# A change to a kernel

A Trainium2 kernel in raw Bass. Each change is traced through the code before it is run; then its result is given, and at the end why.

## The inputs

From the reference program:

~~~python
kernel_name = 'mk_vit_tower_cls_d1_tok_img4096_r4_efc593'
~~~

The reference program's inputs, by name, type and shape:

~~~text
x: float32 [64, 128, 64, 2]
cls_tok: float32 [1, 1, 1024]
L0_tok_log_dt: float32 [128]
L0_tok_B: float32 [128, 64, 2]
L0_tok_inv_A_real: float32 [128, 64]
L0_tok_A_imag: float32 [128, 64]
L0_attn_w_down: float32 [128, 1024]
L0_attn_b_down: float32 [128]
L0_attn_w_up: float32 [1024, 128]
L0_attn_b_up: float32 [1024]
L0_attn_gate1: float32 []
L0_attn_hy_in_w: float32 [552, 128]
L0_attn_hy_conv_w: float32 [288, 1, 7]
L0_attn_hy_conv_b: float32 [288]
L0_attn_hy_dt_bias: float32 [4]
L0_attn_hy_A_log: float32 [4]
L0_attn_hy_D: float32 [4]
L0_attn_hy_fcD_w: float32 [4, 256]
L0_attn_hy_norm_w: float32 [256]
L0_attn_hy_out_w: float32 [128, 256]
L0_ffn_base_W: float32 [1024, 1024]
L0_ffn_base_b: float32 [1024]
L0_ffn_router_W: float32 [15, 1024]
L0_ffn_router_b: float32 [15]
L0_ffn_A: float32 [8, 16, 1024]
L0_ffn_B: float32 [8, 1024, 16]
L0_ffn_expert_map: int32 [15]
~~~

## The kernel

This version passes the check below. Parts that the changes do not touch are left out, as marked.

~~~python
from contextlib import ExitStack
import numpy as np
import concourse.bass as bass
from concourse import mybir
F32 = mybir.dt.float32
F32R = mybir.dt.float32r
I32 = mybir.dt.int32
ALU = mybir.AluOpType
ACT = mybir.ActivationFunctionType
AX = mybir.AxisListType
P = 128
PI = float(np.pi)
# ... lines 13 to 17 left out
class Step:
    def __init__(self, sem, per, unit=1):
        self.sem, self.per, self.unit = sem, per, unit
    def after(self, eng, n, j=None):
        if isinstance(n, int) and n < 0:
# ... lines 23 to 25 left out
def build(nc, x, cls_tok, log_dt, tok_B, inv_A_real, A_imag, w_down, b_down, w_up, b_up, gate1, in_w,
# ... lines 27 to 29 left out
    DM, HID = w_down.shape
    KC = HID // P
# ... lines 32 to 38 left out
    FW = HID + P + NR + 1
    HALF = HID // 2
    BCP = 48
    BIAS_ROWS, BIAS_LO = 64, 32
    TILES = pairs + 1
    CLS = pairs
    with ExitStack() as keep:
# ... lines 46 to 52 left out
        wu_hi = sb("wu_hi", [P, HID], F32R)
        wu_lo = sb("wu_lo", [P, HID], F32R)
        lb_hi = sb("lb_hi", [P, HID], F32R)
        lb_lo = sb("lb_lo", [P, HID], F32R)
# ... lines 57 to 67 left out
        up_bias = sb("up_bias", [P, HID], F32R)
        base_bias = sb("base_bias", [P, HID], F32R)
# ... lines 70 to 86 left out
        T = sb("T", [P, 2, HID])
        HB = sb("HB", [P, 2, HID])
# ... lines 89 to 93 left out
        with ExitStack() as tmp:
            def ts(name, shape, dt=F32):
                return sb(name, shape, dt, tmp)
            stage = [T[:, 0, :], T[:, 1, :], HB[:, 0, :], HB[:, 1, :], ts("st4", [P, HID])[:, :], ts("st5", [P, HID])[:, :]]
# ... lines 98 to 112 left out
            bias_s = ts("bias_s", [BIAS_ROWS, 2, HID])
# ... lines 114 to 165 left out
            for n, (kind, o) in enumerate(pieces):
                rows = NR if kind == "r" else P
                for g in range(2):
                    ks = slice(4 * g, 4 * g + 4)
                    src = [stage[n % NS][0:rows, (4 * g + k) * P:(4 * g + k + 1) * P] for k in range(4)]
                    if kind in "wAr":
                        at = {"w": o * P, "A": HID, "r": HID + P}[kind]
# ... lines 173 to 185 left out
            def _(sp):
                def small(dst, src):
                    sp.dma_start(dst, src).then_inc(s_small, 16)
                sp.dma_start(ldt[:, :], log_dt.unsqueeze(0).broadcast_to([P, NHT])).then_inc(s_first, 16)
                sp.dma_start(ai_s[:, :], A_imag).then_inc(s_first, 16)
                sp.dma_start(ar_s[:, :], inv_A_real).then_inc(s_first, 16)
                sp.dma_start(b_s[:, :, :], tok_B).then_inc(s_first, 16)
# ... lines 193 to 202 left out
                small(bias_s[:, 0, :], b_up.unsqueeze(0).broadcast_to([BIAS_ROWS, HID]))
                small(bias_s[:, 1, :], base_b.unsqueeze(0).broadcast_to([BIAS_ROWS, HID]))
# ... lines 205 to 211 left out
                sp.wait_ge(s_zero, 3)
# ... lines 213 to 216 left out
                for c in range(CHUNKS):
                    sp.wait_ge(s_tab, 2 * c + 2)
                    sp.wait_ge(s_vals, 4 * c + 4)
                    sp.dma_start(tables[c * HCH // 2:(c + 1) * HCH // 2].rearrange("t f b k -> f t b k"),
                                 tab[:, c % 2, :, :].rearrange("f (t b) k -> f t b k", b=2)).then_inc(s_kept[c % 2], 16)
                for k in range(2):
                    sp.wait_ge(s_kept[k], 16 * CHUNKS // 2)
            @block.gpsimd
            def _(pool):
# ... lines 226 to 254 left out
                for k, row in enumerate((0, BIAS_LO)):
                    pool.memset(row_sel[row:row + 1, :].bitcast(F32), 1.0).then_inc(s_sel, 1)
# ... lines 257 to 523 left out
        T2 = sb("T2", [P, HID])
        XM = sb("XM", [P, P])
        carried = nc.dram_tensor("carried", (TILES, P, HID + P), F32, kind="Internal").ap()
        H0 = sb("H0", [P, HID])
# ... lines 528 to 570 left out
        VE2 = sb("VE2", [P, 1])
        RS2 = sb("RS2", [P, 1])
        XHI = sb("XHI", [P, 2, KC, P], F32R)
        XLO = sb("XLO", [P, 2, KC, P], F32R)
        LG = sb("LG", [P, NR])
        NM = sb("NM", [P, 1])
        EL = sb("EL", [P, NR])
        SE = sb("SE", [P, 1])
        RE = sb("RE", [P, 1])
        P8 = sb("P8", [P, 8])
        PQ = sb("PQ", [P, NR])
        PW = sb("PW", [P, NE, NR])
        WE = sb("WE", [P, NE])
        HW = sb("HW", [P, P])
        bO = banks[0:2]
        bR = banks[2]
        bK = banks[3]
        bT = banks[4]
        bX, bY, bZ = banks[5], banks[6], banks[7]
        FC0 = 4 * CS + 16
        NCONV, NDT, NSM = 2 * (TAPS - 1), 13, 8
        per = dict(cls_in=(1, 16), xswap=1, xt=1, xtc=1, wr=1, wi=2, wsum=1, v1=1, v2=1, vsum=1,
                   km=2, hev=4, st1=4, rs1=1, sd1=1, nm1=1, xh1=1, tt=1, tr1=2, xte=2, down=1, gelu=1,
                   pin=3, xms=1, conv0=4, conv=NCONV, cbm=TAPS - 1, cbc=TAPS - 1, dtc=NDT, asp=2, edt=1, xs=3, sz=1, trx=1, gram=1, xse=1,
                   rf=2, rb=2, seg=1, ex=1, g4=2, dd=1, nf=1, nb=1, ns=1, mm=1, xd=1, yy=1, y1=1, yz=1, sq=2,
                   ms=1, rs=1, yn=2, tyn=1, yte=1, outp=1, u2=1, gt=1, gth=1, gtl=1,
                   fetched=(2, 16), upb=(1, 16), baseb=(1, 16), up=2, h1=2, st2=4, rs2=1, nm2=1, xh2=1, tr2=2, xhi=2, xlo=2,
                   rt=1, sm=NSM, se=1, hw=1, trh=1, hwe=1, hwl=1, o=2, fin=2)
        S = {}
        for n, c in per.items():
            c, unit = c if isinstance(c, tuple) else (c, 1)
            S[n] = Step(sem(n), c, unit)
        x_in = [sem("x_in_even"), sem("x_in_odd")]
        stored = [sem("stored_even"), sem("stored_odd")]
        carry = [sem("carry_even"), sem("carry_odd")]
        def wait_x(eng, i, p):
            eng.wait_ge(x_in[p], (i - p) * 24 + 48)
        def wait_carry(eng, t, p):
            if not (isinstance(t, int) and t < 0):
                eng.wait_ge(carry[p], (t - p) * 16 + 32)
        def wait_stored(eng, t, p):
            if not (isinstance(t, int) and t < 0):
                eng.wait_ge(stored[p], (t - p) * 16 + 32)
        def inc(ins, name):
            ins.then_inc(S[name].sem, S[name].unit)
        def wait(eng, n, **at):
            for name, j in at.items():
                S[name].after(eng, n, j)
        def apart(eng):
            eng.nop(nofuse=True)
        def active(i, lag, count):
            return (not isinstance(i, int)) or 0 <= i - lag < count
        def v3(ap, b):
            return ap.rearrange("p (a b) -> p a b", b=b)
        def decays(d, part):
            return AS[:, part, d, :, :].bitcast(F32).rearrange("p a h -> p (a h)").unsqueeze(2) \
                .broadcast_to([P, 2 * NH, CS])
        LOOP_FROM, LOOP_TO, LAST = 8, CLS - 2, TILES + 5
        assert CLS % 2 == 0 and LOOP_TO > LOOP_FROM
        def iterations(eng, body):
            for i in range(LOOP_FROM):
                body(i, i % 2)
            with nc.Fori(LOOP_FROM, LOOP_TO, 2, engines=[eng.engine], hint_back_edge=eng in (nc.vector, nc.scalar)) as m:
                for u in range(2):
                    body(m + u, u)
            for i in range(LOOP_TO, LAST):
                body(i, i % 2)
        with nc.Block() as block:
            @block.sync
            def _(sp):
                def body(i, p):
                    if isinstance(i, int) and i == 0:
                        load_x(0, 0)
                    if active(i, -1, CLS + 1) and not (isinstance(i, int) and i + 1 >= CLS):
                        load_x(i + 1, 1 - p)
                    if isinstance(i, int) and i == CLS:
                        wait(sp, i - 2, xh1=1)
                        wait_carry(sp, i - 2, p)
                        sp.dma_start(T[:, p, :], cls_tok[0].broadcast_to([P, HID])).then_inc(S["cls_in"].sem, 16)
                    if active(i, 5, TILES):
# ... lines 651 to 657 stand in the diff
                        apart(sp)
                        inc(sp.dma_start(T2[:, :], src[:, 0:HID]), "fetched")
                        inc(sp.dma_start(XM[:, :], src[:, HID:HID + P]), "fetched")
                    if active(i, 0, TILES):
                        dst = at(carried, i)
                        wait(sp, i, gelu=1)
                        apart(sp)
                        sp.dma_start(dst[:, HID:HID + P], U[:, p, 0, :]).then_inc(carry[p], 16)
                        wait(sp, i, tt=1)
                        apart(sp)
                        sp.dma_start(dst[:, 0:HID], T[:, p, :]).then_inc(carry[p], 16)
                def at(dram, t):
                    return dram[t] if isinstance(t, int) else dram[bass.ds(t, 1)].rearrange("a f k -> (a f) k")
                def load_x(t, p):
                    wait(sp, t - 2, xt=1, xswap=1, v1=1, wr=1, v2=1, wi=2)
                    apart(sp)
                    tb = tables[t] if isinstance(t, int) else tables[bass.ds(t, 1)].rearrange("a f b k -> (a f) b k")
                    sp.dma_start(TB[:, p, :, :], tb).then_inc(x_in[p], 16)
                    for b in range(2):
                        h = t * 2 + b
                        src = x[:, h, :, :].rearrange("c n r -> c (n r)") if isinstance(t, int) \
                            else x[:, bass.ds(h, 1), :, :].rearrange("c a n r -> c (a n r)")
                        sp.dma_start(XI[CS * b:CS * (b + 1), p, :], src).then_inc(x_in[p], 16)
                def store(t, p):
                    wait(sp, t, fin=2)
                    apart(sp)
                    if isinstance(t, int) and t == CLS:
                        sp.dma_start(out[:, 0, :], HB[0:CS, p, :]).then_inc(stored[p], 16)
                        return
                    for b in range(2):
                        row = t * 2 + b + 1
                        dst = out[:, row, :] if isinstance(t, int) else out[:, bass.ds(row, 1), :].rearrange("c a d -> c (a d)")
                        sp.dma_start(dst, HB[CS * b:CS * (b + 1), p, :]).then_inc(stored[p], 16)
                iterations(sp, body)
                sp.wait_ge(stored[0], 16 * (CLS + 1))
                sp.wait_ge(stored[1], 16 * CLS)
            @block.gpsimd
# ... lines 695 to 700 stand in the diff
                        if A:
                            wait_x(pool, i, p)
                            wait(pool, i - 1, xt=1)
                            apart(pool)
                            xi = XI[:, p, :].rearrange("p (n r) -> p n r", r=2)
                            inc(pool.tensor_copy(XSW[:, :, :], xi[:, :, ::-1]), "xswap")
                    def kernel_q():
                        if A:
                            wait_x(pool, i, p)
                            wait(pool, i - 1, vsum=1)
                            inc(pool.tensor_tensor(V2[:, :, :, :], TB[:, p, :, TQ].unsqueeze(2).broadcast_to([P, 2, 16, 16]),
                                                   TB[:, p, :, TJI].unsqueeze(3).broadcast_to([P, 2, 16, 16]), ALU.mult), "v2")
                    def shift_imag():
                        if A:
                            wait(pool, i, xtc=1)
                            wait(pool, i - 1, wsum=1)
                            inc(pool.tensor_tensor(WI[:, :, :, :], XTC[:, 1, :, :].unsqueeze(2).broadcast_to([P, 2, 3, CS]),
                                                   TB[:, p, :, TSI].unsqueeze(3).broadcast_to([P, 2, 3, CS]), ALU.mult), "wi")
                    def shift_none():
                        if A:
                            wait(pool, i, xtc=1)
                            wait(pool, i - 1, km=2)
                            apart(pool)
                            inc(pool.tensor_copy(W[:, :, 0, :], XTC[:, 0, :, :]), "wi")
                    def gram_back():
                        if G:
                            wait(pool, r, g4=2)
                            wait(pool, r - 1, ns=1)
                            dtB = SP16["dt"][:, 1, :, :].unsqueeze(3).broadcast_to([P, 2, NH, CS])
                            inc(pool.tensor_tensor(NB[:, :, :].rearrange("p (a h) t -> p a h t", a=2),
                                                   GB[:, :, :].unsqueeze(2).broadcast_to([P, 2, NH, CS]), dtB, ALU.mult), "nb")
                    def skip():
                        if G:
                            wait(pool, r, xse=1, dd=1)
                            wait(pool, r - 1, yn=2, tyn=1)
                            inc(pool.tensor_tensor(XD[:, :, :], v3(XS[:, :], HD),
                                                   DD[:, :].unsqueeze(2).broadcast_to([P, 2 * NH, HD]), ALU.mult), "xd")
                    def root_y():
                        if G:
                            wait(pool, r, ms=1)
                            wait(pool, r - 1, yn=2)
                            inc(pool.tensor_tensor(RS[:, :], MS[:, :], half_neg[:, :], ALU.pow), "rs")
                    def root_1():
                        if A1:
                            wait(pool, i, st1=4)
                            wait(pool, i - 1, xh1=1, sd1=1)
                            inc(pool.tensor_tensor(RS1[:, :], VE1[:, :], half_neg[:, 0:1], ALU.pow), "rs1")
                    def deviation_1():
                        if A1:
                            wait(pool, i, rs1=1)
                            wait(pool, i - 1, tt=1)
                            apart(pool)
                            inc(pool.tensor_scalar(SD1[:, :], RS1[:, :], 1.0, 1.0, ALU.mult, ALU.add), "sd1")
                    def carry_h():
                        if A1:
                            wait(pool, i, sd1=1, nm1=1, xh1=1)
# ... lines 757 to 766 stand in the diff
                            apart(pool)
                            inc(pool.dma_start(HB[:, 1 - p, :], base_b.unsqueeze(0).broadcast_to([P, HID]),
                                               accum_op=ALU.add), "baseb")
                    def root_2():
                        if D:
                            wait(pool, td, st2=4)
                            wait(pool, td - 1, xh2=1)
                            inc(pool.tensor_tensor(RS2[:, :], VE2[:, :], half_neg[:, 0:1], ALU.pow), "rs2")
                    def decays_back(part):
                        if H:
                            wait(pool, q, asp=2)
                            wait(pool, r, seg=1)
                            inc(pool.tensor_tensor(RB[:, part, :, :], m_gt[:, :].unsqueeze(1).broadcast_to([P, 2 * NH, CS]),
                                                   decays(1, part), ALU.mult), "rb")
                    def add_bc(s):
                        if H:
                            wait(pool, q, cbm=s)
                            if s > 1:
                                wait(pool, q, cbc=s - 1)
                            inc(pool.tensor_tensor(CB[:, :, s:CS], CB[:, :, s:CS], CM[:, s % 3, :, 0:CS - s], ALU.add), "cbc")
                    bias_base()
                    bias_up()
                    swap()
                    kernel_q()
                    gram_back()
                    shift_imag()
                    shift_none()
                    skip()
                    root_y()
                    root_1()
                    add_bc(1)
                    deviation_1()
                    add_bc(2)
                    add_bc(3)
                    add_bc(4)
                    root_2()
                    add_bc(5)
                    decays_back(0)
                    add_bc(6)
                    decays_back(1)
                    carry_h()
                iterations(pool, body)
            @block.scalar
            def _(act):
                def copy(dst, src, name, scale=1.0):
                    inc(act.activation(dst, src, ACT.Copy, scale=scale), name)
                def body(i, p):
                    A, A1 = active(i, 0, CLS), active(i, 0, TILES)
                    D, E = active(i, 4, TILES), active(i, 5, TILES)
                    H, G = active(i, 1, TILES + 2), active(i, 2, TILES + 2)
                    q, r, td, te = i - 1, i - 2, i - 4, i - 5
                    def conv_first(c):
                        if H:
                            wait(act, q, pin=1 if c < 2 else 2)
                            wait(act, q - 1, trx=1, gram=1)
                            if c < 2:
                                src = bX[:, :].rearrange("p (c g t) -> p c g t", c=2, g=4)[:, c]
                                inc(act.activation(CX[:, c], src, ACT.Identity, bias=cb[:, c:c + 1],
                                                   scale=cw[:, c, TAPS - 1:TAPS]), "conv0")
                            else:
                                src = bY[0:BCP, 0:256].rearrange("p (g t) -> p g t", g=4)
                                inc(act.activation(CB[:, :, :], src, ACT.Identity, bias=cbb[:, 0:1],
                                                   scale=cwb[:, TAPS - 1:TAPS]), "conv0")
                    def keep_bc():
                        if H:
                            wait(act, q, pin=2)
                            wait(act, q - 1, cbm=TAPS - 1)
                            copy(CR[:, :, :], bY[0:BCP, 0:256].rearrange("p (g t) -> p g t", g=4), "conv0")
                    def scale_bc(s):
                        if H:
                            wait(act, q, conv0=4)
                            if s > 3:
                                wait(act, q, cbc=s - 3)
                            else:
                                wait(act, q - 1, cbc=TAPS - 1)
                            k = TAPS - 1 - s
                            copy(CM[:, s % 3, :, 0:CS], CR[:, :, :], "cbm", scale=cwb[:, k:k + 1])
                    def norm_y(a):
                        if G:
                            wait(act, r, rs=1)
                            ya = v3(XD[:, :, :].rearrange("p a b -> p (a b)"), 256)[:, a, :]
                            inc(act.activation(ya, ya, ACT.Copy, scale=RS[:, a:a + 1]), "yn")
                    def norm_1():
# ... lines 850 to 853 left out
                    def norm_2():
                        if D:
                            wait(act, td, nm2=1, rs2=1, h1=2)
                            inc(act.activation(T2[:, :], HB[:, p, :], ACT.Identity, bias=NM2[:, 0:1], scale=RS2[:, 0:1]), "xh2")
                    def gated_hi():
                        if D:
                            wait(act, td, gt=1)
                            wait(act, td - 1, up=2)
# ... lines 862 to 882 left out
                    def exp_router():
                        if E:
                            wait(act, te, sm=2)
                            wait(act, te - 1, sm=NSM)
# ... lines 887 to 900 left out
                    def keep_w():
                        if E:
                            wait(act, te, trh=1)
                            wait(act, te - 1, o=2)
# ... lines 905 to 930 left out
                    def split_hi(g):
                        if D:
                            wait(act, td, tr2=g + 1)
                            wait(act, td - 2, o=2)
# ... lines 935 to 980 left out
            def _(dve):
                TT, TS, STT = dve.tensor_tensor, dve.tensor_scalar, dve.scalar_tensor_tensor
                def body(i, p):
                    A, A1 = active(i, 0, CLS), active(i, 0, TILES)
                    D, E = active(i, 4, TILES), active(i, 5, TILES)
                    H, G = active(i, 1, TILES + 2), active(i, 2, TILES + 2)
                    q, r, td, te = i - 1, i - 2, i - 4, i - 5
# ... lines 988 to 1097 left out
                        if G:
                            wait(dve, r, sq=2)
                            wait(dve, r - 1, rs=1)
                            inc(TS(MS[:, :], SSQ[:, :], 1.0 / DIN, EPS, ALU.mult, ALU.add), "ms")
                    def gated_lo():
                        if D:
                            wait(dve, td, gth=1)
                            inc(TT(GTS[:, 1, :], GT[:, :], GTS[:, 0, :].bitcast(F32), ALU.subtract), "gtl")
                    def weighted_lo():
                        if E:
                            wait(dve, te, hwe=1)
                            inc(STT(HWS[:, 1, :], bR[:, 256:384], 2.0, HWS[:, 0, :].bitcast(F32), ALU.mult, ALU.subtract), "hwl")
                    def layer_out():
                        if G:
                            wait(dve, r, outp=1)
                            wait(dve, r - 1, pin=3)
                            inc(dve.tensor_copy(U[:, p, 1, :], bY[:, 0:P]), "u2")
                    def router(j):
                        if not E:
                            return
                        if j:
                            wait(dve, te, sm=j)
                        if j == 0:
                            wait(dve, te, rt=1)
                            wait(dve, te - 1, se=1)
                            inc(TT(LG[:, :], bR[:, P:P + NR], rbias[:, :], ALU.add), "sm")
                        elif j == 1:
                            wait(dve, te - 1, se=1)
                            inc(dve.tensor_reduce(NM[:, :], LG[:, :], AX.X, ALU.max, negate=True), "sm")
                        elif j == 2:
                            wait(dve, te, se=1)
                            inc(dve.reciprocal(RE[:, :], SE[:, :]), "sm")
                        elif j == 3:
                            apart(dve)
                            inc(dve.max(P8[:, :], EL[:, :]), "sm")
                        elif j == 4:
                            apart(dve)
                            inc(dve.match_replace(PQ[:, :], P8[:, :], EL[:, :], 0.0), "sm")
                        elif j == 5:
                            inc(TT(PQ[:, :], EL[:, :], PQ[:, :], ALU.subtract), "sm")
                        elif j == 6:
                            inc(TT(PW[:, :, :], onehot[:, :, :], PQ[:, :].unsqueeze(1).broadcast_to([P, NE, NR]),
                                   ALU.mult), "sm")
                        elif j == 7:
                            inc(dve.tensor_reduce(WE[:, :], PW[:, :, :], AX.X, ALU.add), "sm")
                        elif j == 8:
                            wait(dve, te - 1, trh=1)
                            inc(STT(HW[:, :].rearrange("p (e r) -> p e r", e=NE), bR[:, 0:P].rearrange("p (e r) -> p e r", e=NE),
                                    RE[:, 0:1], WE[:, :].unsqueeze(2).broadcast_to([P, NE, RK]), ALU.mult, ALU.mult), "hw")
                    def stats_1(j):
                        if not A1:
                            return
                        if j < 2:
                            if isinstance(i, int) and i == CLS:
                                dve.wait_ge(S["cls_in"].sem, 16)
                            else:
                                wait(dve, i, hev=4)
                            inc(dve.bn_stats(ST1[:, j, :], T[:, p, HALF * j:HALF * (j + 1)]), "st1")
                        elif j == 2:
                            wait(dve, i, st1=2)
                            wait(dve, i - 1, nm1=1)
                            apart(dve)
                            inc(dve.bn_aggr(MV1[:, :], ST1[:, :, :].rearrange("p a b -> p (a b)")), "st1")
                        else:
                            wait(dve, i, st1=3)
                            inc(TS(VE1[:, :], MV1[:, 1:2], EPS, None, ALU.add), "st1")
                    def shift_1():
                        if A1:
                            wait(dve, i, rs1=1)
                            wait(dve, i - 1, xh1=1, tt=1)
                            inc(STT(NM1[:, :], MV1[:, 0:1], -1.0, RS1[:, 0:1], ALU.mult, ALU.mult), "nm1")
                    def gated_a():
                        if D:
                            wait(dve, td, fetched=2)
                            inc(TS(XM[:, :], XM[:, :], al1[:, 0:1], None, ALU.mult), "xms")
                    def gated_b():
                        if D:
                            wait(dve, td, xms=1)
                            wait(dve, r, outp=1)
                            wait(dve, td - 1, gth=1, gtl=1)
# ... lines 1178 to 1184 stand in the diff
                    def stats_2(j):
                        if not D:
                            return
                        if j < 2:
                            wait(dve, td, h1=j + 1)
                            inc(dve.bn_stats(ST2[:, j, :], HB[:, p, HALF * j:HALF * (j + 1)]), "st2")
                        elif j == 2:
                            wait(dve, td, st2=2)
                            apart(dve)
                            inc(dve.bn_aggr(MV2[:, :], ST2[:, :, :].rearrange("p a b -> p (a b)")), "st2")
                        else:
                            wait(dve, td, st2=3)
                            inc(TS(VE2[:, :], MV2[:, 1:2], EPS, None, ALU.add), "st2")
                    def shift_2():
                        if D:
                            wait(dve, td, rs2=1)
                            wait(dve, td - 1, xh2=1)
                            inc(STT(NM2[:, :], MV2[:, 0:1], -1.0, RS2[:, 0:1], ALU.mult, ALU.mult), "nm2")
                    def split_lo(g):
                        if D:
                            wait(dve, td, xhi=g + 1)
                            wait(dve, td - 2, o=2)
                            ks = slice(4 * g, 4 * g + 4)
                            inc(TT(XLO[:, p, ks, :], v3(bT[:, :], P), XHI[:, p, ks, :].bitcast(F32), ALU.subtract), "xlo")
                    def decays_forth(part):
                        if H:
                            wait(dve, q, asp=part + 1)
                            wait(dve, r, seg=1)
                            inc(TT(RF[:, part, :, :], m_lt[:, :].unsqueeze(1).broadcast_to([P, 2 * NH, CS]),
                                   decays(0, part), ALU.mult), "rf")
                    def split_decays(part):
                        if H:
                            if part == 0:
                                wait(dve, q, dtc=NDT)
                                wait(dve, r, rb=2, rf=2)
                                inc(dve.tensor_copy(AS[:, 0], SP16["aa"][:, :, :, :]), "asp")
                            else:
                                wait(dve, q, asp=1)
                                inc(TT(AS[:, 1], SP16["aa"][:, :, :, :], AS[:, 0].bitcast(F32), ALU.subtract), "asp")
                    def final(h):
                        if E:
                            wait(dve, te, o=h + 1, baseb=1)
                            c = slice(HALF * h, HALF * (h + 1))
                            inc(TT(HB[:, 1 - p, c], bO[h][:, :], HB[:, 1 - p, c], ALU.add), "fin")
                    kernel_p()
                    gram(0)
                    gram(1)
                    kernel_sum()
                    gram_forth()
                    gram_sum()
                    mix_matrix()
                    shift_real()
                    skip_scale()
                    shift_sum()
                    add_skip()
                    times_z()
                    mean_square()
                    conv(1, 0)
                    conv(1, 1)
                    conv(2, 0)
                    conv(2, 1)
                    conv(3, 0)
                    conv(3, 1)
                    stats_1(0)
                    gated_a()
                    router(0)
                    stats_1(1)
                    router(1)
                    layer_out()
                    gated_b()
                    stats_1(2)
                    conv(4, 0)
                    router(2)
                    gated_lo()
                    stats_1(3)
                    router(3)
                    conv(4, 1)
                    conv(5, 0)
                    router(4)
                    router(5)
# ... lines 1265 to 1302 left out
            def _(pe):
                mm, tr = pe.matmul, pe.transpose
                def body(i, p):
                    A, A1 = active(i, 0, CLS), active(i, 0, TILES)
                    D, E = active(i, 4, TILES), active(i, 5, TILES)
                    H, G = active(i, 1, TILES + 2), active(i, 2, TILES + 2)
                    q, r, td, te = i - 1, i - 2, i - 4, i - 5
# ... lines 1310 to 1316 left out
                    def route(a, b):
                        if E:
                            if a == 0:
                                wait(pe, te, xlo=2)
                                wait(pe, te - 1, hwl=1)
                            ins = ffn(HID, FW, bR, range(a, b), last=KC - 1)
                            if b == KC:
                                inc(ins, "rt")
                    def bases(h, a, b):
                        if E:
                            if a == 0:
                                wait(pe, te, xlo=2)
                                wait(pe, te - 1, fin=h + 1)
                            ffn(HALF * h, HALF * (h + 1), bO[h], range(a, b))
                    def turn_h():
                        if E:
                            wait(pe, te, hw=1)
                            inc(tr(bR[:, 256:256 + P], HW[:, :], ident[:, :]), "trh")
                    def lora(h):
                        if E:
                            wait(pe, te, hwl=1)
# ... lines 1338 to 1341 left out
                    def up(h):
                        if D:
                            if h == 0:
                                wait(pe, td, gtl=1)
                                bT_free(UP)
                            else:
                                wait(pe, td, h1=1)
# ... lines 1349 to 1351 left out
                            inc(mm(bT[:, :], GTS[:, 0, :], wu_lo[:, c], start=False, stop=True), "up")
                    def turn_d(g):
                        if D:
                            if g == 0:
                                wait(pe, td, xh2=1)
                                bT_free(TURN_D)
                            else:
                                wait(pe, td, xlo=1)
                            for k in range(4):
                                ins = tr(bT[:, P * k:P * (k + 1)], T2[:, (4 * g + k) * P:(4 * g + k + 1) * P], ident[:, :])
# ... lines 1362 to 1372 left out
                    def bT_free(user):
                        if user == TURN_D:
                            wait(pe, min(i, CLS) if isinstance(i, int) else i, xte=2)
                            wait(pe, td, h1=2)
                        elif user == TURN_A:
                            if D:
                                wait(pe, td, h1=2)
                            wait(pe, td - 1, xlo=2)
                        else:
                            wait(pe, td - 1, xlo=2)
                            wait(pe, min(i - 1, CLS) if isinstance(i, int) else i - 1, xte=2)
# ... lines 1384 to 1415 left out
                    def project_bc():
                        if H:
                            wait(pe, min(q, TILES - 1) if isinstance(i, int) else q, gelu=1)
                            wait(pe, r, u2=1)
                            wait(pe, td, gt=1)
# ... lines 1421 to 1431 left out
                    def u_ready():
                        wait(pe, min(q, TILES - 1) if isinstance(i, int) else q, gelu=1)
# ... lines 1434 to 1519 left out
                    up(0)
                    bases(1, 3, 4)
                    bases(0, 6, 7)
                    up(1)
# ... lines 1524 to 1561 left out
~~~

## The check

Each version is built for the chip and then run in the instruction-level simulator with its race detector on. The run must end, and the outputs must be finite and agree with the reference within bounds. A version can fail by a data race, a semaphore race, a deadlock, NaN or inf, wrong values, a read of memory that it has not written, or a refusal by the build. The simulator fills memory that was never written with NaN and refuses most reads of bytes that still belong to an earlier tile.

## Change 1, to the kernel above

~~~diff
--- before.py
+++ after.py
@@ -651,7 +651,7 @@
                         store(i - 5, 1 - p)
                     if active(i, 3, TILES):
                         src = at(carried, i - 3)
-                        wait_carry(sp, i - 3, 1 - p)
+                        wait(sp, i - 3, upb=1)
                         wait(sp, i - 4, tr2=2)
                         apart(sp)
                         wait(sp, i - 4, gt=1)
@@ -695,6 +695,7 @@
             def _(pool):
                 def body(i, p):
                     A, A1, D, E = active(i, 0, CLS), active(i, 0, TILES), active(i, 4, TILES), active(i, 5, TILES)
+                    B = active(i, 2, TILES)
                     H, G = active(i, 1, TILES + 2), active(i, 2, TILES + 2)
                     q, r, td, te = i - 1, i - 2, i - 4, i - 5
                     def swap():
@@ -757,10 +758,14 @@
                             apart(pool)
                             inc(pool.tensor_scalar(T[:, p, :], T[:, p, :], SD1[:, 0:1], NM1[:, 0:1], ALU.mult, ALU.add), "tt")
                     def bias_up():
-                        if D:
-                            wait(pool, td, fetched=2)
+                        if B:
+                            t = i - 2
+                            wait_carry(pool, t, p)
+                            wait(pool, t - 1, upb=1)
                             apart(pool)
-                            inc(pool.dma_start(T2[:, :], b_up.unsqueeze(0).broadcast_to([P, HID]), accum_op=ALU.add), "upb")
+                            row = carried[t] if isinstance(t, int) else carried[bass.ds(t, 1)].rearrange("a f k -> (a f) k")
+                            inc(pool.dma_start(row[:, 0:HID], b_up.unsqueeze(0).broadcast_to([P, HID]),
+                                               accum_op=ALU.add), "upb")
                     def bias_base():
                         if E:
                             wait(pool, te, xh2=1)
@@ -1178,7 +1183,7 @@
                             inc(STT(GT[:, :], bY[:, P:2 * P], be1[:, 0:1], XM[:, :], ALU.mult, ALU.add), "gt")
                     def residual(h):
                         if D:
-                            wait(dve, td, up=h + 1, upb=1)
+                            wait(dve, td, up=h + 1, fetched=2)
                             wait_stored(dve, td - 2, p)
                             c = slice(HALF * h, HALF * (h + 1))
                             inc(TT(HB[:, p, c], bT[:, :], T2[:, c], ALU.add), "h1")
~~~

### Trace

1. Hunks in order.
   - SP fetch: `wait_carry(sp, i - 3, 1 - p)` becomes `wait(sp, i - 3, upb=1)`. Touches semaphores `carry` and `upb`, DRAM `carried`, SBUF `T2` and `XM`.
   - Pool body: new flag `B = active(i, 2, TILES)`.
   - `bias_up`: runs under `B` for t = i-2 instead of td = i-4. It waits on `carry[p]` and its own previous `upb`, and accumulates `b_up` into `carried[t][:, 0:HID]` instead of `T2`.
   - `residual`: `upb=1` becomes `fetched=2` before `T2` is read and `HB[:, p, c]` written.

2. Counts. `wait_carry` asks for `(t - p) * 16 + 32`. Each tile adds 16 twice, once for the `U` part and once for the `T` part.
   - t=0, p=0: 32. t=1, p=1: 32. t=2, p=0: 64. All equal 32 times the number of tiles of that parity so far.
   - In `bias_up`, t = i-2 has the parity of i, so `wait_carry(pool, t, p)` names the right semaphore. The old SP wait used i-3 with `1 - p`, also right for its tile.
   - Last trip: i = CLS+2, t = CLS, even because of `assert CLS % 2 == 0`, so p=0 and the target is 16*CLS+32, the total that tiles 0, 2, ..., CLS give.
   - The `upb` entry is `(1, 16)`: one DMA per tile, still exactly one for each t in 0..TILES-1. The new calls run at i = 2..TILES+1, inside `LAST = TILES + 5`.

3. First trips. At i=2, t=0: the pool waits for carry[0] >= 32, and `wait(pool, -1, upb=1)` has a negative integer index, which `after` singles out with `n < 0`; its body is left out, but calls such as `wait(pool, i - 1, ...)` at i=0 rely on the same case. The accumulate adds 16 to `upb`. At i=3 the SP fetches tile 0 after `upb` for tile 0. At i=4 DVE's `residual` uses tile 0. In the loop, m starts at 8, so t = 6 and 7 on the first pass, and no index is negative.

4. Does the fetch of `XM` still follow the write of `carried[t][:, HID:HID + P]`? The fetch no longer waits on `carry`. The pool waits for 32 per tile, hence for both carry DMAs, before it issues the accumulate; the accumulate's completion meets the SP's `upb` wait. The chain is carry landed, pool wait, accumulate landed, SP fetch. The Trainium skill's DMA page says the full completion count means the data has landed. It closes for both halves of the row.

5. Is the accumulate alone on its bytes? The same page warns that an accumulate reads its destination and writes later, and any other write in between is lost. The other writer of `carried[t][:, 0:HID]` is the carry DMA, awaited first. The reader is the fetch, held by `wait(sp, i - 3, upb=1)`. Each tile has its own row of `carried`, so tile t+1 writes elsewhere. The `b_up` source repeats by broadcast, which that page allows on the source side; each destination element is named once.

6. Can increments of another tile meet a wait? For `upb`, `wait(pool, t - 1, upb=1)` precedes each issue, so only one accumulate is in flight. For `carry[p]`, could tile t+2's DMAs add counts before tile t's have landed? The fetch's old wait did not prevent that: at iteration i it waited for tile i-3, while tile i-1 of the same parity had been issued one iteration before. The protection can come from writers of `T[:, p]` and `U[:, p, 0, :]` waiting for the earlier read of those buffers; the waits on `carry` there are left out, except the CLS load's, which prints `wait_carry(sp, i - 2, p)`. The change does not edit them. Without that ordering the buffer reuse itself would race, and the starting version is stated to pass. The new wait is for tile t at the same threshold, so it needs no stronger ordering.

7. Deadlock? The pool at iteration i now stops near its start for carry of tile i-2. That DMA is issued in SP iteration i-2, after `gelu(i-2)` and `tt(i-2)`. `tt(i-2)` comes from `carry_h`, at the end of pool iteration i-2.
   - Before issuing it, SP iteration i-2 waits for `upb(i-5)`, made at pool iteration i-3; `tr2(i-6)` and `gt(i-6)`, made by PE and DVE at their iteration i-2; and `fin(i-7)`, whose `baseb` is issued at the start of pool iteration i-2.
   - `tr2(i-6)` needs `xh2` and `h1` of that tile, then `fetched(i-6)` from SP iteration i-3, and `rs2(i-6)` from pool iteration i-2.
   Every printed demand on the pool is from iteration i-2 or earlier, so no edge returns to pool iteration i. With i=10: carry(8) is in SP iteration 8, needing `upb(5)` from pool iteration 7. The producer of `gelu` is left out, but its place is unchanged, and even one made in iteration 9 would leave pool iteration 10 out of the cycle unless it needed something from that iteration.

8. In the other direction, SP iteration i waits `upb(i-3)`, from pool iteration i-1. At i=10 that is tile 7 at pool iteration 9, which needs carry(7), issued in SP iteration 7. No cycle.

9. `residual` with `fetched=2`. The unit is 16 and the count 2, so the target is 32*td+32: both the `T2` and `XM` loads have landed. The old `upb` wait was there for the bias add; now the bias is already in the row. `T2` is rewritten by the next fetch only after `tr2=2` of the earlier tile, which follows `xh2` and both `h1`. `XM` waits for `gt`. No pool access to `T2` remains.

10. Did the old `upb` edge from pool to DVE protect something else? Checked among pool reads of DVE data: `VE2` by `root_2`, covered by `shift_2` waiting `rs2`; `VE1`, covered by `nm1` after `rs1`; `MS`, covered by `wait(dve, r - 1, rs=1)`. `HB[:, p]` reuse is covered by `wait_stored(dve, td - 2, p)`, and `final` waits `baseb`. On the pool side, losing `fetched` harms nothing printed: `bias_base` waits `xh2`, `root_2` waits `st2=4`.

11. Legality. The accumulating DMA is on the Pool queue, where the skill places accumulation, and it speaks of accumulation in HBM as well as SBUF. Both sides are [P, HID] and fp32, with no cast. The dynamic form `carried[bass.ds(t, 1)].rearrange("a f k -> (a f) k")` matches the SP helper `at`. `carried` is created in `build` before the block, and `b_up` is a parameter. A register-offset DRAM destination on a Pool accumulate has no printed precedent; the skill does not say it is refused. The waits stand before `apart(pool)` as elsewhere.

12. Values. Before: fetch T, add b_up, add the up product. Now: the row becomes T + b_up, is fetched, and the product is added. The fp32 additions keep their order. `T` in SBUF is not changed by the bias, and the printed reader of the carried row is the fetch.

13. Weighing. No printed line yields a fault. The riskiest new access is the accumulate into `carried[t][:, 0:HID]`, between the carry store and the fetch; `wait_carry(pool, t, p)` closes one side and `wait(sp, i - 3, upb=1)` the other. Residual risk is the dynamic DRAM destination and unseen waits. The forecast is a pass.

Verdict before the run: it passes the check (chance of passing: 85 in 100).

### Result

The version failed with a semaphore race.

~~~text
SemaphoreRace: DVE (I-4918) waits for semaphore $201 baseb >= 16, which can be met by Pool (I-1673) (incremented it to 16) and also by Pool (I-1744) (incremented it to 32): on hardware the wait may pass after either.
~~~

## Trying a fix

DVE's `final` for tile 0 waits `baseb` >= 16. Pool's DMA for tile 0 brings `baseb` to 16, and the one for tile 1 brings it to 32. `bias_base` waits only for `xh2` of its tile. Before the change, iteration 5 issued `baseb` of tile 0 and then `upb` of tile 1 on Pool's queue. `residual` of tile 1 waited for that `upb`, and `xh2` of tile 1 followed, so the next `baseb` came after the first had landed. Moving `bias_up` to i - 2 and giving `residual` `fetched=2` cut this chain, which step 10 missed. A repair must order each `baseb` increment after the previous DMA's full increment. A wait in `bias_base` does so directly, without waiting for `final`. The other moved DMA, `upb`, already has such a wait.

~~~diff
--- before.py
+++ after.py
@@ -770,4 +770,5 @@
                         if E:
                             wait(pool, te, xh2=1)
+                            wait(pool, te - 1, baseb=1)
                             apart(pool)
                             inc(pool.dma_start(HB[:, 1 - p, :], base_b.unsqueeze(0).broadcast_to([P, HID]),
~~~

Tile 1's `baseb` DMA is issued only after the count of 16 has landed, so its increment follows those that DVE's wait counted. The same holds for every later tile; at tile 0 the negative index skips the wait. The awaited DMA was issued one iteration earlier and needs nothing later, so no deadlock arises. Counts and space stay as they were. A left-out wait that leaned on the old `upb` edge remains the main risk, and seems small. Chance of passing: 87 in 100.

The patched version passed the check.

The pass confirms that one wait on the previous `baseb` closes the reported race and that no further fault shows in the check; it was not run on a chip. This is a cure: two `baseb` DMAs no longer overlap, and the whole change stays. The try's "The other moved DMA, `upb`" is inexact: only `bias_up` moved, while `bias_base` kept its place. Its "A repair must order each `baseb` increment after the previous DMA's full increment" is too strict in form: separate even and odd semaphores for `baseb`, as with `carry`, would serve here too.

## Why change 1 failed

An increment that a wait did not count is safe if ordered after that wait or after the increments it counted. The DMA page says each increment lands after that SDMA engine's earlier writes, and that on SWDGE all 16 engines post one. A full `upb` thus implied the earlier `baseb`. On hardware, increments from two DMAs could sum to 16, so `final` may touch `HB` mid-accumulate (not run).

The trace in hindsight. Step 10 went wrong. It asked what the old `upb` edge protected, then looked mainly at compute reads and closed `HB` with "`final` waits `baseb`", assuming that this wait could be met in one way only. It did not ask what ordered successive `baseb` increments. Step 6 asked the right question but put it only to `upb` and `carry`. Step 13's "No printed line yields a fault" was therefore false as well.

The printed code showed the gap: `bias_base` has no `baseb` wait, and `bias_base()` is called before `bias_up()`. So the new `wait(pool, t - 1, upb=1)` in iteration 6 comes after `baseb` of tile 1 has been issued. Tracing `xh2` of tile 1 back through `h1` and `fetched` reaches `upb` of tile 1, now from iteration 3, too early to order `baseb` of tile 0. Where `final` sits among DVE's calls is left out; the message shows that it supplied no order.

To carry over. When a DMA is moved earlier on its queue or a wait on it is dropped, check every other DMA issued ahead of its old place: the next increment of that DMA's semaphore may have been ordered only through the moved DMA's completion.
